# A change to a kernel

A Trainium2 kernel in raw Bass. Each change is traced through the code before it is run; then its result is given, and at the end why.

## The inputs

The reference program's inputs, by name, type and shape:

~~~text
x: float32 [16, 3, 256, 256]
txt: float32 [16, 512, 256]
L0_attn_Wq: float32 [256, 256]
L0_attn_Wk: float32 [256, 256]
L0_attn_Wv: float32 [256, 256]
L0_attn_Wo: float32 [256, 256]
L0_ffn_w_gate: float32 [704, 256]
L0_ffn_w_up: float32 [704, 256]
L0_ffn_w_down: float32 [256, 704]
~~~

## The kernel

This version passes the check below. Parts that the changes do not touch are left out, as marked.

~~~python
from contextlib import ExitStack
import concourse.bass as bass
from concourse import mybir
F32 = mybir.dt.float32
F16 = mybir.dt.float16
BF16 = mybir.dt.bfloat16
U16 = mybir.dt.uint16
U32 = mybir.dt.uint32
ALU = mybir.AluOpType
ACT = mybir.ActivationFunctionType
AX = mybir.AxisListType
P = 128
TILES = 6
PAIRS = TILES // 2
D = 256
KT = D // P
S = TILES * P
IMG_TOKENS = 2 * P
CH = 3
ROWS = 4
PADW = D + 2
INNER = 704
# ... lines 23 to 26 left out
BLK = 16
PBLK = 2 * D // BLK
FBLK = INNER // BLK
# ... lines 30 to 33 left out
GRID_MAX = 6.0
SCALE_MIN = 1e-12
TIE_DOWN = 1.0 + 2.0 ** -22
MAGIC = 96.0
# ... lines 38 to 43 stand in the diff
    N = B * PAIRS
    with ExitStack() as ctx:
        def sb(name, shape, dt=F32):
            return ctx.enter_context(nc.sbuf_tensor(name, shape, dt))
        def ps(name, shape):
            return ctx.enter_context(nc.psum_tensor(name, shape, F32))
        def sem(name):
            return ctx.enter_context(nc.semaphore(name))
# ... lines 52 to 54 left out
        half_pow = sb("half_pow", [P, 2])
        img = sb("img", [P, CH, ROWS, D])
        vsum = sb("vsum", [P, CH, 2, D])
        smooth = sb("smooth", [P, CH, 2, PADW])
# ... lines 59 to 65 stand in the diff
        var = sb("var", [P, 4, 2])
        rstd = sb("rstd", [P, 2])
        xn = sb("xn", [P, 2, D])
        xnT = sb("xnT", [P, 2, 2, KT, S], F16)
        yT = sb("yT", [P, 2, 2, KT, S], F16)
        vo = sb("vo", [P, 2, 2, TILES, D], F16)
        negmax = sb("negmax", [P, 2])
        rowsum = sb("rowsum", [P, 2])
        rinv = sb("rinv", [P, 2])
        prob = sb("prob", [P, 2, S])
        probT = sb("probT", [P, 2, 2, S], F16)
        h1 = sb("h1", [P, 2, TILES, D])
        stats2 = sb("stats2", [P, 2, 6])
        mean2 = sb("mean2", [P, 2])
        var2 = sb("var2", [P, 4, 2])
        rstd2 = sb("rstd2", [P, 2])
        pair_x = sb("pair_x", [P, 2 * D])
        pair_v = sb("pair_v", [P, 2 * D])
        pair_r = sb("pair_r", [P, 3, 2 * D], BF16)
        pair_s = sb("pair_s", [P, 4, PBLK])
        xqT = sb("xqT", [P, PAIRS, 2, 2, KT, P], F16)
        gated = sb("gated", [P, 2, INNER])
        ffn_v = sb("ffn_v", [P, 2, INNER])
        ffn_r = sb("ffn_r", [P, 3, INNER], BF16)
        ffn_s = sb("ffn_s", [P, 2, 5, FBLK])
        row_s = sb("row_s", [P, 2, 2])
        down_s = sb("down_s", [P, 2])
        hqT = sb("hqT", [P, 2, KC, P], F16)
        res = sb("res", [P, PAIRS, 2, D])
        qk = sb("qk", [P, 2, KT, D], F16)
        vw = sb("vw", [P, 2, KT, D], F16)
        gT = sb("gT", [P, 2, KT, INNER], F16)
        uT = sb("uT", [P, 2, KT, INNER], F16)
        dT = sb("dT", [P, 2, KC, D], F16)
        w_size = sb("w_size", [P, 5, 2])
# ... lines 101 to 103 left out
        w_in = sb("w_in", [P, 4, KT, D])
        stage = sb("stage", [P, 4, KT * D])
# ... lines 106 to 109 left out
        wscale = sb("wscale", [P, 4, WGRP * D // BLK])
# ... lines 111 to 119 left out
        text_loaded = [sem("text_loaded_a"), sem("text_loaded_b")]
        out_stored = [sem(f"out_stored_{q}") for q in range(PAIRS)]
# ... lines 122 to 132 left out
        w_rounded = sem("w_rounded")
# ... lines 134 to 137 left out
        hsum_ready = sem("hsum_ready")
        grad_x = sem("grad_x")
        grad_y = sem("grad_y")
        grad_scale = sem("grad_scale")
# ... lines 142 to 147 stand in the diff
        xn_ready = sem("xn_ready")
        xn_turned = sem("xn_turned")
        xn_hi = sem("xn_hi")
        xn_lo = sem("xn_lo")
# ... lines 152 to 165 left out
        attn_taken = sem("attn_taken")
        ln2_var = sem("ln2_var")
        ln2_rstd = sem("ln2_rstd")
        pair_scaled = sem("pair_scaled")
        pair_arg = sem("pair_arg")
        pair_rounded = sem("pair_rounded")
        pair_quantised = sem("pair_quantised")
# ... lines 173 to 177 left out
        gated_ready = sem("gated_ready")
        ffn_scaled = sem("ffn_scaled")
        ffn_arg = sem("ffn_arg")
        ffn_rounded = sem("ffn_rounded")
# ... lines 182 to 189 left out
        vec_step = sem("vec_step")
        def there(J, off, n=N):
            return not isinstance(J, int) or 0 <= J + off < n
        def has_batch(b):
            return not isinstance(b, int) or 0 <= b < B
        FIRST = -5
        LOOP0 = PAIRS * 2
        TURNS = (N - 4 - LOOP0) // (PAIRS * 2)
        LOOP1 = LOOP0 + TURNS * PAIRS * 2
        END = N + 5
        def run(eng, slot, between=None, around=None):
            for J in range(FIRST, LOOP0):
                slot(J, J // PAIRS, J % PAIRS, J // PAIRS % 2)
                if between and 0 <= J < 3:
                    between(J)
            with eng.Fori(0, TURNS) as turn_no:
                if around:
                    around(turn_no)
                for k in range(2 * PAIRS):
                    slot(turn_no * (2 * PAIRS) + (LOOP0 + k), turn_no * 2 + (LOOP0 + k) // PAIRS,
                         (LOOP0 + k) % PAIRS, (LOOP0 + k) // PAIRS % 2)
            if around:
                around(None)
            for J in range(LOOP1, END):
                slot(J, J // PAIRS, J % PAIRS, J // PAIRS % 2)
        def batch_of(b, j, off):
            return b + (j + off) // PAIRS, (j + off) // PAIRS % 2
        WEIGHTS = ((WROWS, WGRP * D), (WROWS, WGRP * D), (P, KT * INNER))
# ... lines 218 to 220 left out
        def _(sp):
# ... lines 222 to 229 left out
            for n, w in enumerate((Wq, Wk, Wv, Wo)):
# ... lines 231 to 238 left out
            def slot(J, b, j, par):
                if isinstance(J, int) and J == -2:
                    sp.wait_ge(w_product, 2)
                    load_ffn_weight(0)
                part = (j + 1) % PAIRS
                if part < 2 and there(J, 4):
                    bt, dp = batch_of(b, j, 4)
                    if there(J, 1):
                        sp.wait_ge(ln1_var, J + 1 + 1)
                    if there(J, -1):
                        sp.wait_ge(attn_taken, 2 * (J - 1) + 2)
                    sp.dma_start(h[:, (par + dp) % 2, 2 + 2 * part:4 + 2 * part, :],
                                 txt[bt].rearrange("(p r) d -> p r d", p=P)[:, 2 * part:2 * part + 2, :])\
                        .then_inc(text_loaded[part], 16)
                if j == 0 and has_batch(b + 2):
# ... lines 254 to 257 left out
                if there(J, -4):
                    bo, _ = batch_of(b, j, -4)
                    q = (j - 4) % PAIRS
# ... lines 261 to 265 left out
            for q in range(PAIRS):
                sp.wait_ge(out_stored[q], 16 * B)
        @block.gpsimd
        def _(pool):
# ... lines 270 to 273 left out
            nc.gpsimd.memset(half_pow[:], -0.5)
            nc.gpsimd.memset(ones[:], 1.0)
            pool.wait_ge(pool_step, 2)
            nc.gpsimd.tensor_scalar(neg_ident[:], ident[:], -1.0, 0.0, ALU.mult, ALU.add).then_inc(consts_ready, 1)
            def times_blocks(o, a, s):
                n = s.shape[-1]
                return nc.gpsimd.tensor_tensor(o.rearrange("p (n k) -> p n k", k=BLK),
                                               a.rearrange("p (n k) -> p n k", k=BLK),
                                               s.unsqueeze(2).broadcast_to([o.shape[0], n, BLK]), ALU.mult)
            def ffn_weight(n):
                parts, cols = WEIGHTS[n]
                w, s = wbuf[0:parts, 0:cols], wscale[0:parts, :, 0:cols // BLK]
                pool.wait_ge(w_scaled, n + 1)
                times_blocks(w, w, s[:, 3]).then_inc(w_arg, 1)
                pool.wait_ge(w_rounded, n + 1)
                times_blocks(w, wr[0:parts, 0, 0:cols], s[:, 1]).then_inc(w_quantised, 1)
            def ffn_arg_of(f, t):
                pool.wait_ge(ffn_scaled, 2 * f + t + 1)
                times_blocks(ffn_v[:, t], gated[:, t], ffn_s[:, t, 3]).then_inc(ffn_arg, 1)
            def ffn_value_of(f, t):
                pool.wait_ge(ffn_rounded, 2 * f + t + 1)
                times_blocks(ffn_v[:, t], ffn_r[:, 2], ffn_s[:, t, 4]).then_inc(ffn_quantised, 1)
# ... lines 296 to 333 stand in the diff
                if j == 2 and has_batch(b + 2):
                    bs = b + 2
                    pool.wait_ge(smooth_ready, bs + 1)
                    if not isinstance(bs, int) or bs > 0:
# ... lines 338 to 344 stand in the diff
        def _(act):
            for n in range(TURN_A):
                act.wait_ge(w_turned, n + 1)
                nc.scalar.copy(wT[:, n].rearrange("p k n -> p (k n)"), turn[:, 0, :]).then_inc(w_hi, 1)
# ... lines 349 to 362 left out
            def turned_copy(dst, src, ready, n, done):
                act.wait_ge(ready, n)
                nc.scalar.copy(dst, src).then_inc(done, 1)
            def slot(J, b, j, par):
                def exp(t):
                    act.wait_ge(max_ready, 2 * J + t + 1)
                    nc.scalar.activation(prob[:, t, :], prob[:, t, :], ACT.Exp, bias=negmax[:, t:t + 1], scale=-1.0,
                                         accum_out=rowsum[:, t:t + 1]).then_inc(exp_ready, 1)
                def silu(t, a):
                    f = J - 3
                    act.wait_ge(gate_up_ready, 4 * f + 2 * t + a + 1)
                    if a == 0 and (not isinstance(f, int) or f > 0):
# ... lines 375 to 380 stand in the diff
                if there(J, -4):
                    turned_copy(hq[1], turn_flat, hq_rest, 2 * (J - 4) + 1, hq_lo)
                if there(J, 0):
                    exp(0)
                if there(J, -2):
                    turned_copy(xqT[:, (j - 2) % PAIRS, 0].rearrange("p a k t -> p (a k t)"), turn[:, 0, :],
                                xq_turned, J - 2 + 1, xq_hi)
# ... lines 388 to 399 stand in the diff
                    turned_copy(yT[:, dp, 0, :, tok], rows[:, 1, :].rearrange("p (k t) -> p k t", k=KT),
                                y_ready, J + 3 + 1, y_hi)
                    turned_copy(vo[:, dp, 0, 2 * prep:2 * prep + 2].rearrange("p a n -> p (a n)"), rows[:, 0, :],
                                vo_ready, J + 3 + 1, vo_hi)
                if there(J, 0):
# ... lines 405 to 410 stand in the diff
                if there(J, -3):
                    silu(1, 0)
                if there(J, 0):
# ... lines 414 to 423 stand in the diff
                    act.wait_ge(square_sum, b + 1 + 1)
                    nc.scalar.activation(grad[:, 0], grad[:, 0], ACT.Sqrt).then_inc(rooted, 1)
            run(act, slot, ffn_weight)
        @block.tensor
        def _(pe):
# ... lines 429 to 434 left out
            def flip(src, dst, first):
                return nc.tensor.matmul(dst, src, ident[0:src.shape[0], 0:src.shape[0]], start=first, stop=True,
                                        is_transpose=True, skip_group_check=True)
            def flip_row(src, starts):
                for c, s in enumerate(starts):
                    last = flip(src[:, s:s + P], turn_flat[:, c * P:(c + 1) * P], c % 4 == 0)
# ... lines 441 to 457 left out
            for n, (lhs, rhs) in enumerate(((wT[:, 0], wT[:, 1]), (wT[:, 2], w_in[:, 3]))):
                for k in range(KT):
                    for m in range(KT):
                        last = mm(rows[:, n, k * D:(k + 1) * D], lhs[:, m, k * P:(k + 1) * P], rhs[:, m, :],
# ... lines 462 to 469 left out
            def ffn_weight(n):
# ... lines 471 to 474 left out
                for k in range(KT):
                    if k:
                        pe.wait_ge(w_lo, 2 + n * KT + k)
                    if n < 2:
                        for g in range(WGRP):
                            last = flip(wbuf[0:parts, g * D + k * P:g * D + (k + 1) * P],
# ... lines 481 to 487 left out
            def slot(J, b, j, par):
                def energies(t):
# ... lines 490 to 492 left out
                    else:
                        pe.wait_ge(y_lo, J - j + PAIRS)
                        if not isinstance(J, int) or J > 0:
                            pe.wait_ge(max_ready, 2 * J)
                    for bank, (lo_, hi_) in enumerate(((0, 512), (512, S))):
                        for k in range(KT):
                            last = mm3(energy[:, bank, 0:hi_ - lo_],
                                       [yT[:, par, q, k, tile * P:(tile + 1) * P] for q in range(2)],
                                       [xnT[:, par, q, k, lo_:hi_] for q in range(2)], k == 0, k == KT - 1)
# ... lines 502 to 512 left out
                def attend(a, ap, t, bank):
                    pe.wait_ge(prob_lo, 2 * a + t + 1)
                    for i in range(TILES):
                        last = mm3(rows[:, bank, 0:D], [probT[:, t, q, i * P:(i + 1) * P] for q in range(2)],
# ... lines 517 to 530 left out
                def turn_hq(f, t):
                    pe.wait_ge(ffn_quantised, 2 * f + t + 1)
                    flip_row(ffn_v[:, t], CHUNKS).then_inc(hq_turned, 1)
# ... lines 534 to 536 left out
                def down(f, t, bank):
# ... lines 538 to 542 left out
                prep, dp = PREP[j], 1 - par
# ... lines 544 to 558 left out
                if there(J, -2):
                    pe.wait_ge(pair_quantised, J - 2 + 1)
# ... lines 561 to 565 left out
                if there(J, 3):
                    pe.wait_ge(xn_ready, J + 3 + 1)
                    if there(J, 2):
                        pe.wait_ge(xn_lo, J + 3)
                    for k in range(KT):
                        for a in range(2):
                            i = k * 2 + a
                            last = flip(xn[:, a, k * P:(k + 1) * P], turn[:, 1, i * P:(i + 1) * P], i == 0)
                    last.then_inc(xn_turned, 1)
                if there(J, 0):
                    energies(1)
                if there(J, -4):
                    if there(J, -1):
                        pe.wait_ge(attn_taken, 2 * (J - 1) + 1)
                    else:
                        pe.wait_ge(down_taken, 2 * (J - 5) + 1)
                    down(J - 4, 0, 0)
# ... lines 583 to 591 left out
                if there(J, 3):
                    pe.wait_ge(xn_lo, J + 3 + 1)
                    if there(J, -1):
                        pe.wait_ge(attn_taken, 2 * (J - 1) + 2)
                    elif there(J, 2):
                        pe.wait_ge(y_lo, J + 3)
                    for m in range(KT):
                        for k in range(KT):
                            last = mm3(rows[:, 1, m * D:(m + 1) * D],
                                       [qk[:, q, k, m * P:(m + 1) * P] for q in range(2)],
                                       [xnT[:, dp, q, k, prep * D:(prep + 1) * D] for q in range(2)],
# ... lines 603 to 606 left out
                    elif there(J, -1):
                        pe.wait_ge(attn_taken, 2 * (J - 1) + 1)
                    elif there(J, 2):
                        pe.wait_ge(vo_lo, J + 3)
                    for a in range(2):
                        tile = 2 * prep + a
                        for k in range(KT):
                            last = mm3(rows[:, 0, a * D:(a + 1) * D],
                                       [xnT[:, dp, q, k, tile * P:(tile + 1) * P] for q in range(2)],
# ... lines 616 to 628 left out
                if there(J, -4):
                    if there(J, 3):
                        pe.wait_ge(y_lo, J + 3 + 1)
                    elif there(J, -1):
                        pe.wait_ge(attn_taken, 2 * (J - 1) + 2)
                    else:
                        pe.wait_ge(down_taken, 2 * (J - 5) + 2)
                    down(J - 4, 1, 1)
# ... lines 637 to 640 left out
                if there(J, 0):
# ... lines 642 to 646 left out
                    if not isinstance(J, int) or J - j >= 0:
                        pe.wait_ge(vo_lo, J - j + PAIRS)
                    attend(J, par, 0, 0)
# ... lines 650 to 657 left out
        @block.vector
        def _(dve):
            step = [0, 0, 0]
# ... lines 661 to 691 stand in the diff
                nc.vector.tensor_tensor(dst, src, hi, ALU.subtract).then_inc(done, 1)
            def size_of(n, parts):
                nc.vector.tensor_scalar(diag[0:parts, 0:parts], ident[0:parts, 0:parts], wmax[0:parts, 0:1], None,
                                        ALU.mult).then_inc(w_diag, 1)
                dve.wait_ge(w_spread, n + 1)
                tick(nc.vector.tensor_reduce(wmax[:, 1:2], turn[:, 0, 0:parts], AX.X, ALU.max))
                settle()
                tick(nc.vector.tensor_scalar(w_size[:, n, 0:1].bitcast(U32), wmax[:, 1:2].bitcast(U32), EXP_BITS,
                                             None, ALU.bitwise_and))
                settle()
                tick(nc.vector.tensor_scalar(w_size[:, n, 0:1], w_size[:, n, 0:1], TINY, None, ALU.max))
                settle()
                tick(nc.vector.reciprocal(w_size[:, n, 1:2], w_size[:, n, 0:1]))
            nc.vector.memset(img[:], 0.0).then_inc(zeros_ready, 1)
            nc.vector.memset(smooth[:], 0.0).then_inc(zeros_ready, 1)
            nc.vector.memset(vdiff[:], 0.0).then_inc(zeros_ready, 1)
            dve.wait_ge(zeros_ready, 3)
            dve.wait_ge(consts_ready, 1)
            for n, w in enumerate((qk, vw)):
                dve.wait_ge(w_copied, n + 1)
                tick(nc.vector.tensor_reduce(wmax[:, 0:1], wprod, AX.X, ALU.max, apply_absolute_value=True))
                settle()
                size_of(n, P)
                settle()
                hi = w[:, 0].rearrange("p k n -> p (k n)")
                tick(nc.vector.tensor_scalar(hi, wprod, w_size[:, n, 1:2], None, ALU.mult))
                settle()
                nc.vector.scalar_tensor_tensor(w[:, 1].rearrange("p k n -> p (k n)"), wprod, w_size[:, n, 1:2],
                                               hi, ALU.mult, ALU.subtract).then_inc(w_lo, 1)
            tick(nc.vector.tensor_scalar(neg_qk[:], w_size[:, 0, 0:1], -SCALE, None, ALU.mult))
            def ffn_weight(n):
# ... lines 723 to 743 stand in the diff
                        w2 = (gT, uT)[n]
                        lo_part(w2[:, 1, k].rearrange("p (a b) -> p a b", a=2), turn[:, :, 0:HALF],
                                w2[:, 0, k].rearrange("p (a b) -> p a b", a=2), w_hi, at, w_lo)
                    else:
                        lo_part(dT[:, 1, :, k * P:(k + 1) * P], turn_flat.rearrange("p (c n) -> p c n", c=KC),
                                dT[:, 0, :, k * P:(k + 1) * P], w_hi, at, w_lo)
                if n == 2:
# ... lines 751 to 770 stand in the diff
                def row_max(t):
                    dve.wait_ge(energy_ready, 2 * J + t + 1)
                    if prev:
                        dve.wait_ge(prob_turned, 2 * (J - 1) + t + 1)
                    nc.vector.tensor_scalar(prob[:, t, :], energy_flat, neg_qk[:, 0:1], None, ALU.mult, ALU.min,
                                            accum_out=negmax[:, t:t + 1]).then_inc(max_ready, 1)
                def residual(a, t, bank):
                    ab, _ = (par, 0) if a is J else ((par if j else 1 - par), 0)
                    q = j if a is J else (j - 1) % PAIRS
                    dve.wait_ge(attended, 2 * a + t + 1)
                    nc.vector.scalar_tensor_tensor(h1[:, ab, 2 * q + t, :], rows[:, bank, 0:D], rinv[:, t:t + 1],
                                                   h[:, ab, 2 * q + t, :], ALU.mult, ALU.add).then_inc(attn_taken, 1)
                def gate(f, t, a):
                    dve.wait_ge(silu_ready, 4 * f + 2 * t + a + 1)
                    g = gated[:, t, a * HALF:(a + 1) * HALF]
                    nc.vector.scalar_tensor_tensor(g, gu[:, 1, 0:HALF], w_size[:, 3, 0:1], g, ALU.mult, ALU.mult)\
# ... lines 787 to 803 stand in the diff
                    bf, fp = batch_of(b, j, -4)
                    dve.wait_ge(down_ready, 2 * f + t + 1)
                    if t == 0 and there(J, -7):
                        dve.wait_ge(out_stored[q], 16 * bf)
# ... lines 808 to 969 stand in the diff
                    assert step[1] == STEPS_TURN or STEPS_TURN == 0
                    step[0] = step[2] + TURNS * STEPS_TURN
                else:
                    step[2] = step[0] + step[1]
                    step[0] = step[2] + turn_no * STEPS_TURN
                step[1] = 0
# ... lines 976 to 979 left out
def kernel(**inputs):
# ... lines 981 to 990 left out
    for i, (shape, dtype) in enumerate(_OUTS):
# ... lines 992 to 996 left out
~~~

## The check

Each version is built for the chip and then run in the instruction-level simulator with its race detector on. The run must end, and the outputs must be finite and agree with the reference within bounds. A version can fail by a data race, a semaphore race, a deadlock, NaN or inf, wrong values, a read of memory that it has not written, or a refusal by the build. The simulator fills memory that was never written with NaN and refuses most reads of bytes that still belong to an earlier tile. The race detector takes semaphore waits and drains, with what follows from them, as order. Queue order serves between TensorE's matmuls and transposes, except in the row-tile case below; on another engine it does not order a compute instruction's write after an earlier compute instruction's read, whatever the distance. It also counts as data races, when nothing orders them, two engines on one PSUM bank and 32-partition quadrant, reads included; two matmuls from different row tiles of one tiling mode into one bank and quadrant; and two Pool instructions in which different Q7 cores both read or both write the same 16 partitions, the cores being counted from each operand's start partition. A wait on an engine's compute instruction covers its earlier compute instructions. Most reads of SBUF or PSUM bytes last written under another tensor's name are refused, padding included.

## Change 1, to the kernel above

~~~diff
--- before.py
+++ after.py
@@ -38,6 +38,7 @@
 EXP_HI = 0x7F80
 EXP_BITS = 0x7F800000
 TINY = 1e-30
+SIZE_DOWN = 2.0 ** -12
 PREP = [1, 2, 0]
 def early_fusion_kernel(nc, x, txt, Wq, Wk, Wv, Wo, w_gate, w_up, w_down, out):
     B = x.shape[0]
@@ -59,7 +60,7 @@
         vdiff = sb("vdiff", [P, CH, 2, PADW])
         hsum = sb("hsum", [P, CH, 2, D])
         grad = sb("grad", [P, 2, CH, 2, D])
-        gmax = sb("gmax", [P, 2])
+        grad_size = sb("grad_size", [P, 4])
         h = sb("h", [P, 2, TILES, D])
         stats = sb("stats", [P, 2, 6])
         mean = sb("mean", [P, 2])
@@ -142,6 +143,8 @@
         squared = sem("squared")
         square_sum = sem("square_sum")
         rooted = sem("rooted")
+        channel_sum = sem("channel_sum")
+        grad_abs = sem("grad_abs")
         image_tokens = sem("image_tokens")
         ln1_var = sem("ln1_var")
         ln1_rstd = sem("ln1_rstd")
@@ -296,38 +299,40 @@
             def slot(J, b, j, par):
                 if there(J, -4):
                     ffn_arg_of(J - 4, 1)
+                if j == 1 and has_batch(b + 1):
+                    pool.wait_ge(rooted, b + 1 + 1)
+                    nc.gpsimd.tensor_tensor(grad[:, 0, 0], grad[:, 0, 0], grad[:, 0, 1], ALU.add)\
+                        .then_inc(channel_sum, 1)
+                    pool.wait_ge(channel_sum, 2 * (b + 1) + 1)
+                    nc.gpsimd.tensor_tensor(grad[:, 0, 0], grad[:, 0, 0], grad[:, 0, 2], ALU.add)\
+                        .then_inc(channel_sum, 1)
+                if there(J, -4):
+                    ffn_value_of(J - 4, 1)
                 if there(J, -1):
                     pool.wait_ge(ln2_var, J - 1 + 1)
                     nc.gpsimd.tensor_tensor(rstd2[:], var2[:, 3], half_pow[:], ALU.pow).then_inc(ln2_rstd, 1)
-                if there(J, -4):
-                    ffn_value_of(J - 4, 1)
-                if there(J, -1):
-                    pool.wait_ge(pair_scaled, J - 1 + 1)
-                    times_blocks(pair_v[:], pair_x[:], pair_s[:, 3]).then_inc(pair_arg, 1)
+                if there(J, 4):
+                    pool.wait_ge(ln1_var, J + 4 + 1)
+                    nc.gpsimd.tensor_tensor(rstd[:], var[:, 3], half_pow[:], ALU.pow).then_inc(ln1_rstd, 1)
                 if j == 1 and has_batch(b + 2):
                     bs = b + 2
                     pool.wait_ge(img_loaded, 48 * bs + 48)
                     if not isinstance(bs, int) or bs > 0:
-                        pool.wait_ge(grad_scale, bs)
+                        pool.wait_ge(grad_y, bs)
                     else:
                         pool.wait_ge(zeros_ready, 3)
                     nc.gpsimd.tensor_tensor(vsum[:], img[:, :, 0:2, :], img[:, :, 2:4, :], ALU.add)\
                         .then_inc(vsum_ready, 1)
-                if there(J, -1):
-                    pool.wait_ge(pair_rounded, J - 1 + 1)
-                    times_blocks(pair_v[:], pair_r[:, 2], pair_s[:, 1]).then_inc(pair_quantised, 1)
-                if there(J, 4):
-                    pool.wait_ge(ln1_var, J + 4 + 1)
-                    nc.gpsimd.tensor_tensor(rstd[:], var[:, 3], half_pow[:], ALU.pow).then_inc(ln1_rstd, 1)
-                if j == 0 and has_batch(b + 1):
-                    pool.wait_ge(squared, b + 1 + 1)
-                    nc.gpsimd.tensor_tensor(grad[:, 0], grad[:, 0], grad[:, 1], ALU.add).then_inc(square_sum, 1)
                 if j == 2 and has_batch(b + 2):
                     pool.wait_ge(vdiff_ready, b + 2 + 1)
                     nc.gpsimd.tensor_tensor(hsum[:], vdiff[:, :, :, 0:D], vdiff[:, :, :, 2:PADW], ALU.add)\
                         .then_inc(hsum_ready, 1)
-                if there(J, -3):
-                    ffn_arg_of(J - 3, 0)
+                if there(J, -1):
+                    pool.wait_ge(pair_scaled, J - 1 + 1)
+                    times_blocks(pair_v[:], pair_x[:], pair_s[:, 3]).then_inc(pair_arg, 1)
+                if j == 0 and has_batch(b + 1):
+                    pool.wait_ge(squared, 2 * (b + 1) + 2)
+                    nc.gpsimd.tensor_tensor(grad[:, 0], grad[:, 0], grad[:, 1], ALU.add).then_inc(square_sum, 1)
                 if j == 1 and has_batch(b + 2):
                     nc.gpsimd.tensor_tensor(vdiff[:, :, :, 1:D + 1], img[:, :, 2:4, :], img[:, :, 0:2, :],
                                             ALU.subtract).then_inc(vdiff_ready, 1)
@@ -338,7 +343,11 @@
                         pool.wait_ge(image_tokens, bs)
                     nc.gpsimd.tensor_tensor(grad[:, 0], smooth[:, :, :, 2:PADW], smooth[:, :, :, 0:D],
                                             ALU.subtract).then_inc(grad_x, 1)
+                if there(J, -1):
+                    pool.wait_ge(pair_rounded, J - 1 + 1)
+                    times_blocks(pair_v[:], pair_r[:, 2], pair_s[:, 1]).then_inc(pair_quantised, 1)
                 if there(J, -3):
+                    ffn_arg_of(J - 3, 0)
                     ffn_value_of(J - 3, 0)
             run(pool, slot, ffn_weight)
         @block.scalar
@@ -375,6 +384,10 @@
                         act.wait_ge(ffn_arg, 2 * (f - 1) + t + 1)
                     nc.scalar.activation(gated[:, t, a * HALF:(a + 1) * HALF], gu[:, 0, 0:HALF], ACT.Silu,
                                          scale=w_size[:, 2, 0:1]).then_inc(silu_ready, 1)
+                def square(g):
+                    act.wait_ge(grad_scale, b + 1 + 1)
+                    nc.scalar.activation(grad[:, g], grad[:, g], ACT.Square, scale=grad_size[:, 3:4])\
+                        .then_inc(squared, 1)
                 hq = [hqT[:, part].rearrange("p k t -> p (k t)") for part in range(2)]
                 prep, dp = PREP[j], 1 - par
                 tok = slice(prep * 2 * P, (prep + 1) * 2 * P)
@@ -388,12 +401,21 @@
                 if there(J, 3):
                     turned_copy(xnT[:, dp, 0, :, tok], turn[:, 1, :].rearrange("p (k t) -> p k t", k=KT),
                                 xn_turned, J + 3 + 1, xn_hi)
+                if j == 0 and has_batch(b + 1):
+                    for g, made in enumerate((grad_x, grad_y)):
+                        act.wait_ge(made, b + 1 + 1)
+                        if g:
+                            act.wait_ge(grad_abs, 2 * (b + 1) + 1)
+                        nc.scalar.activation(smooth[:, :, :, 1:D + 1], grad[:, g], ACT.Abs, scale=SIZE_DOWN,
+                                             accum_out=grad_size[:, g:g + 1]).then_inc(grad_abs, 1)
                 if there(J, 0):
                     exp(1)
                 if there(J, -4):
                     turned_copy(hq[0], turn_flat, hq_turned, 2 * (J - 4) + 2, hq_hi)
                 if there(J, -3):
                     silu(0, 0)
+                if j == 0 and has_batch(b + 1):
+                    square(0)
                 if there(J, -4):
                     turned_copy(hq[1], turn_flat, hq_rest, 2 * (J - 4) + 2, hq_lo)
                 if there(J, 3):
@@ -405,6 +427,8 @@
                     turned_copy(probT[:, 0, 0], turn_flat, prob_turned, 2 * J + 1, prob_hi)
                 if there(J, -3):
                     silu(0, 1)
+                if j == 0 and has_batch(b + 1):
+                    square(1)
                 if there(J, 0):
                     turned_copy(probT[:, 0, 1], turn_flat, prob_rest, 2 * J + 1, prob_lo)
                     turned_copy(probT[:, 1, 0], turn_flat, prob_turned, 2 * J + 2, prob_hi)
@@ -414,10 +438,6 @@
                     turned_copy(probT[:, 1, 1], turn_flat, prob_rest, 2 * J + 2, prob_lo)
                 if there(J, -3):
                     silu(1, 1)
-                if j == 2 and has_batch(b + 2):
-                    act.wait_ge(grad_scale, b + 2 + 1)
-                    flat = grad[:, :].rearrange("p a c r w -> p (a c r w)")
-                    nc.scalar.activation(flat, flat, ACT.Square, scale=gmax[:, 1:2]).then_inc(squared, 1)
                 if there(J, -3):
                     turned_copy(hq[0], turn_flat, hq_turned, 2 * (J - 3) + 1, hq_hi)
                 if j == 0 and has_batch(b + 1):
@@ -661,31 +681,35 @@
             def tick(ins):
                 ins.then_inc(vec_step, 1)
                 step[1] += 1
+                return step_now()
+            def step_now():
                 return step[0] + step[1]
             def settle(mark=None):
-                dve.wait_ge(vec_step, step[0] + step[1] if mark is None else mark)
+                dve.wait_ge(vec_step, step_now() if mark is None else mark)
             def block_max(src, s):
-                tick(nc.vector.tensor_reduce(s, src.rearrange("p (n k) -> p n k", k=BLK), AX.X, ALU.max,
-                                             apply_absolute_value=True))
-            def block_scales(s):
-                settle()
-                tick(nc.vector.tensor_scalar(s[:, 2], s[:, 0], TIE_DOWN / GRID_MAX, SCALE_MIN, ALU.mult, ALU.max))
+                return tick(nc.vector.tensor_reduce(s, src.rearrange("p (n k) -> p n k", k=BLK), AX.X, ALU.max,
+                                                    apply_absolute_value=True))
+            def block_scales(s, mark):
+                settle(mark)
+                down = tick(nc.vector.tensor_scalar(s[:, 2], s[:, 0], TIE_DOWN / GRID_MAX, SCALE_MIN, ALU.mult,
+                                                    ALU.max))
                 tick(nc.vector.tensor_scalar(s[:, 1], s[:, 0], 1.0 / GRID_MAX, SCALE_MIN, ALU.mult, ALU.max))
+                return down
             def upper_half(v, r):
                 upper = v.bitcast(U16).rearrange("p (n two) -> p n two", two=2)[:, :, 1]
-                tick(nc.vector.tensor_scalar(r[:, 0].bitcast(U16), upper, 1, None, ALU.bitwise_or))
-            def exponent(r):
-                settle()
-                tick(nc.vector.tensor_scalar(r[:, 1].bitcast(U16), r[:, 0].bitcast(U16), EXP_HI, None,
-                                             ALU.bitwise_and))
-            def rounding_constant(r):
-                settle()
-                tick(nc.vector.tensor_scalar(r[:, 1], r[:, 1], 1.0, MAGIC, ALU.max, ALU.mult))
-            def add_constant(r):
-                settle()
-                tick(nc.vector.tensor_tensor(r[:, 0], r[:, 0], r[:, 1], ALU.add))
-            def grid_value(r, into=2):
-                settle()
+                return tick(nc.vector.tensor_scalar(r[:, 0].bitcast(U16), upper, 1, None, ALU.bitwise_or))
+            def exponent(r, mark):
+                settle(mark)
+                return tick(nc.vector.tensor_scalar(r[:, 1].bitcast(U16), r[:, 0].bitcast(U16), EXP_HI, None,
+                                                    ALU.bitwise_and))
+            def rounding_constant(r, mark):
+                settle(mark)
+                return tick(nc.vector.tensor_scalar(r[:, 1], r[:, 1], 1.0, MAGIC, ALU.max, ALU.mult))
+            def add_constant(r, mark):
+                settle(mark)
+                return tick(nc.vector.tensor_tensor(r[:, 0], r[:, 0], r[:, 1], ALU.add))
+            def grid_value(r, mark, into=2):
+                settle(mark)
                 return nc.vector.tensor_tensor(r[:, into], r[:, 0], r[:, 1], ALU.subtract)
             def lo_part(dst, src, hi, ready, n, done):
                 dve.wait_ge(ready, n)
@@ -723,21 +747,19 @@
                 parts, cols = WEIGHTS[n]
                 w, s, r = wbuf[0:parts, 0:cols], wscale[0:parts, :, 0:cols // BLK], wr[0:parts, :, 0:cols]
                 dve.wait_ge(ffn_w_loaded, 16 * (n + 1))
-                block_max(w, s[:, 0])
-                settle()
+                mark = block_max(w, s[:, 0])
+                settle(mark)
                 tick(nc.vector.tensor_reduce(wmax[0:parts, 0:1], s[:, 0], AX.X, ALU.max))
                 settle()
                 size_of(2 + n, parts)
-                block_scales(s)
+                block_scales(s, mark)
                 settle()
                 tick(nc.vector.tensor_scalar(s[:, 1], s[:, 1], w_size[0:parts, 2 + n, 1:2], None, ALU.mult))
                 nc.vector.reciprocal(s[:, 3], s[:, 2]).then_inc(w_scaled, 1)
                 dve.wait_ge(w_arg, n + 1)
-                upper_half(w, r)
-                exponent(r)
-                rounding_constant(r)
-                add_constant(r)
-                grid_value(r, 0).then_inc(w_rounded, 1)
+                mark = exponent(r, upper_half(w, r))
+                mark = add_constant(r, rounding_constant(r, mark))
+                grid_value(r, mark, 0).then_inc(w_rounded, 1)
                 for k in range(KT):
                     at = TURN_A + n * KT + k + 1
                     if n < 2:
@@ -751,20 +773,22 @@
                     dve.wait_ge(w_lo, 2 + 3 * KT)
                     for part in range(2):
                         nc.vector.memset(dT[0:OVERLAP, part, KC - 1, :], 0.0).then_inc(zeros_ready, 1)
-            def half_moments(st, v):
-                settle()
-                tick(nc.vector.tensor_tensor(v[:, 0], st[:, :, 1], st[:, :, 4], ALU.add))
-                tick(nc.vector.tensor_tensor(v[:, 1], st[:, :, 1], st[:, :, 4], ALU.subtract))
-                tick(nc.vector.tensor_tensor(v[:, 2], st[:, :, 2], st[:, :, 5], ALU.add))
-            def mean_and_gap(m, v):
-                settle()
+            def half_moments(st, v, mark):
+                settle(mark)
+                return (tick(nc.vector.tensor_tensor(v[:, 1], st[:, :, 1], st[:, :, 4], ALU.subtract)),
+                        tick(nc.vector.tensor_tensor(v[:, 0], st[:, :, 1], st[:, :, 4], ALU.add)),
+                        tick(nc.vector.tensor_tensor(v[:, 2], st[:, :, 2], st[:, :, 5], ALU.add)))
+            def mean_and_gap(m, v, marks):
+                settle(marks[0])
+                tick(nc.vector.tensor_tensor(v[:, 1], v[:, 1], v[:, 1], ALU.mult))
+                settle(marks[1])
                 tick(nc.vector.tensor_scalar(m[:], v[:, 0], 0.5, None, ALU.mult))
-                tick(nc.vector.tensor_tensor(v[:, 1], v[:, 1], v[:, 1], ALU.mult))
-            def sum_squares(v):
-                settle()
-                tick(nc.vector.scalar_tensor_tensor(v[:, 2], v[:, 1], D / 4.0, v[:, 2], ALU.mult, ALU.add))
-            def var_eps(v, done):
-                settle()
+                return step_now()
+            def sum_squares(v, mark):
+                settle(mark)
+                return tick(nc.vector.scalar_tensor_tensor(v[:, 2], v[:, 1], D / 4.0, v[:, 2], ALU.mult, ALU.add))
+            def var_eps(v, mark, done):
+                settle(mark)
                 nc.vector.tensor_scalar(v[:, 3], v[:, 2], 1.0 / D, EPS, ALU.mult, ALU.add).then_inc(done, 1)
             def slot(J, b, j, par):
                 att, prev, ffn, old = there(J, 0), there(J, -1), there(J, -3), there(J, -4)
@@ -787,17 +811,19 @@
                         .then_inc(gated_ready, 1)
                 def hidden_max(f, t):
                     dve.wait_ge(gated_ready, 4 * f + 2 * t + 2)
-                    block_max(gated[:, t], ffn_s[:, t, 0])
-                def hidden_scales(f, t):
+                    return block_max(gated[:, t], ffn_s[:, t, 0])
+                def hidden_scales(f, t, mark):
                     s = ffn_s[:, t]
-                    block_scales(s)
-                    settle()
+                    down = block_scales(s, mark)
+                    plain = step_now()
+                    settle(down)
                     nc.vector.reciprocal(s[:, 3], s[:, 2]).then_inc(ffn_scaled, 1)
-                    tick(nc.vector.tensor_reduce(row_s[:, t, 0:1], s[:, 1], AX.X, ALU.max))
-                    settle()
-                    tick(nc.vector.reciprocal(row_s[:, t, 1:2], row_s[:, t, 0:1]))
+                    settle(plain)
+                    largest = tick(nc.vector.tensor_reduce(row_s[:, t, 0:1], s[:, 1], AX.X, ALU.max))
+                    settle(largest)
+                    inverse = tick(nc.vector.reciprocal(row_s[:, t, 1:2], row_s[:, t, 0:1]))
                     tick(nc.vector.tensor_tensor(down_s[:, t:t + 1], row_s[:, t, 0:1], w_size[:, 4, 0:1], ALU.mult))
-                    settle()
+                    settle(inverse)
                     tick(nc.vector.tensor_scalar(s[:, 4], s[:, 1], row_s[:, t, 1:2], None, ALU.mult))
                 def finish(f, t, bank):
                     q = (j - 4) % PAIRS
@@ -808,162 +834,169 @@
                     nc.vector.scalar_tensor_tensor(res[:, q, t, :], rows[:, bank, 0:D], down_s[:, t:t + 1],
                                                    h1[:, (par + fp) % 2, 2 * q + t, :], ALU.mult, ALU.add)\
                         .then_inc(down_taken, 1)
+                pq, pp = (j - 1) % PAIRS, par if j else 1 - par
+                prep, dp = PREP[j], 1 - par
+                tok = slice(prep * 2 * P, (prep + 1) * 2 * P)
+                lb, ldp = batch_of(b, j, 4)
+                lpar, lpart = (par + ldp) % 2, (j + 1) % PAIRS
+                lq = PREP[lpart]
+                later = there(J, 4)
+                def normalise(t):
+                    ins = nc.vector.tensor_scalar(xn[:, t, :], h[:, lpar, 2 * lq + t, :], mean[:, t:t + 1],
+                                                  rstd[:, t:t + 1], ALU.subtract, ALU.mult)
+                    if t:
+                        ins.then_inc(xn_ready, 1)
+                    else:
+                        tick(ins)
                 if old:
                     gate(J - 4, 1, 1)
-                    hidden_max(J - 4, 1)
+                    mark = hidden_max(J - 4, 1)
                 if att:
                     row_max(0)
                 if old:
-                    hidden_scales(J - 4, 1)
+                    hidden_scales(J - 4, 1, mark)
                 if prev:
                     residual(J - 1, 1, 1)
-                pq = (j - 1) % PAIRS
-                pp = par if j else 1 - par
-                if prev:
-                    dve.wait_ge(attn_taken, 2 * (J - 1) + 2)
-                    for t in range(2):
-                        tick(nc.vector.bn_stats(stats2[:, t, :], h1[:, pp, 2 * pq + t, :]))
                 if there(J, -2):
                     q = (j - 2) % PAIRS
                     lo_part(xqT[:, q, 1].rearrange("p a k t -> p (a k t)"), turn[:, 0, :],
                             xqT[:, q, 0].rearrange("p a k t -> p (a k t)"), xq_hi, J - 2 + 1, xq_lo)
-                prep, dp = PREP[j], 1 - par
-                tok = slice(prep * 2 * P, (prep + 1) * 2 * P)
+                if prev:
+                    dve.wait_ge(attn_taken, 2 * (J - 1) + 2)
+                    for t in range(2):
+                        moments = tick(nc.vector.bn_stats(stats2[:, t, :], h1[:, pp, 2 * pq + t, :]))
                 if there(J, 3):
                     lo_part(xnT[:, dp, 1, :, tok], turn[:, 1, :].rearrange("p (k t) -> p k t", k=KT),
                             xnT[:, dp, 0, :, tok], xn_hi, J + 3 + 1, xn_lo)
                 if old:
                     dve.wait_ge(ffn_arg, 2 * (J - 4) + 2)
                     dve.wait_ge(ffn_quantised, 2 * (J - 4) + 1)
-                    upper_half(ffn_v[:, 1], ffn_r)
-                if prev:
-                    half_moments(stats2, var2)
+                    mark = upper_half(ffn_v[:, 1], ffn_r)
+                if prev:
+                    moments = half_moments(stats2, var2, moments)
                 if old:
-                    exponent(ffn_r)
-                if prev:
-                    mean_and_gap(mean2, var2)
+                    mark = exponent(ffn_r, mark)
+                if prev:
+                    moments = mean_and_gap(mean2, var2, moments)
                 if old:
-                    rounding_constant(ffn_r)
-                if prev:
-                    sum_squares(var2)
+                    mark = rounding_constant(ffn_r, mark)
+                if prev:
+                    moments = sum_squares(var2, moments)
                 if old:
-                    add_constant(ffn_r)
-                if prev:
-                    var_eps(var2, ln2_var)
+                    mark = add_constant(ffn_r, mark)
+                if prev:
+                    var_eps(var2, moments, ln2_var)
                 if old:
-                    grid_value(ffn_r).then_inc(ffn_rounded, 1)
+                    grid_value(ffn_r, mark).then_inc(ffn_rounded, 1)
                 if att:
                     row_max(1)
+                if j == 1 and has_batch(b + 1):
+                    dve.wait_ge(channel_sum, 2 * (b + 1) + 2)
+                    nc.vector.tensor_scalar(h[:, 1 - par, 0:2, :], grad[:, 0, 0], grad_size[:, 2:3], None, ALU.mult)\
+                        .then_inc(image_tokens, 1)
+                if later:
+                    if lpart < 2:
+                        dve.wait_ge(text_loaded[lpart], 16 * lb + 16)
+                    else:
+                        dve.wait_ge(image_tokens, lb + 1)
+                    for t in range(2):
+                        moments = tick(nc.vector.bn_stats(stats[:, t, :], h[:, lpar, 2 * lq + t, :]))
                 if old:
                     finish(J - 4, 0, 0)
+                if later:
+                    moments = half_moments(stats, var, moments)
+                    moments = mean_and_gap(mean, var, moments)
                 if prev:
                     dve.wait_ge(ln2_rstd, J - 1 + 1)
                     for t in range(2):
-                        tick(nc.vector.tensor_scalar(pair_x[:, t * D:(t + 1) * D], h1[:, pp, 2 * pq + t, :],
-                                                     mean2[:, t:t + 1], rstd2[:, t:t + 1],
-                                                     ALU.subtract, ALU.mult))
-                    settle()
-                    block_max(pair_x[:], pair_s[:, 0])
+                        mark = tick(nc.vector.tensor_scalar(pair_x[:, t * D:(t + 1) * D], h1[:, pp, 2 * pq + t, :],
+                                                            mean2[:, t:t + 1], rstd2[:, t:t + 1],
+                                                            ALU.subtract, ALU.mult))
+                if later:
+                    moments = sum_squares(var, moments)
+                if prev:
+                    settle(mark)
+                    mark = block_max(pair_x[:], pair_s[:, 0])
+                if later:
+                    var_eps(var, moments, ln1_var)
                 if att:
                     dve.wait_ge(exp_ready, 2 * J + 2)
                     if prev:
                         dve.wait_ge(attn_taken, 2 * (J - 1) + 2)
-                    tick(nc.vector.reciprocal(rinv[:], rowsum[:]))
-                if prev:
-                    block_scales(pair_s)
-                    settle()
+                    sums = tick(nc.vector.reciprocal(rinv[:], rowsum[:]))
+                if prev:
+                    down = block_scales(pair_s, mark)
+                    settle(down)
                     if there(J, -2):
                         dve.wait_ge(xq_turned, J - 2 + 1)
                     nc.vector.reciprocal(pair_s[:, 3], pair_s[:, 2]).then_inc(pair_scaled, 1)
                 if att:
+                    settle(sums)
+                    tick(nc.vector.tensor_scalar(rinv[:], rinv[:], w_size[:, 1, 0:1], None, ALU.mult))
+                if j == 0 and has_batch(b + 1):
+                    dve.wait_ge(grad_abs, 2 * (b + 1) + 2)
+                    tick(nc.vector.tensor_tensor(grad_size[:, 2:3], grad_size[:, 0:1], grad_size[:, 1:2], ALU.add))
                     settle()
-                    tick(nc.vector.tensor_scalar(rinv[:], rinv[:], w_size[:, 1, 0:1], None, ALU.mult))
+                    tick(nc.vector.tensor_scalar(grad_size[:, 2:3], grad_size[:, 2:3], TINY, None, ALU.max))
+                    settle()
+                    nc.vector.reciprocal(grad_size[:, 3:4], grad_size[:, 2:3]).then_inc(grad_scale, 1)
                 if ffn:
                     gate(J - 3, 0, 0)
                 if j == 1 and has_batch(b + 2):
                     dve.wait_ge(vsum_ready, b + 2 + 1)
                     nc.vector.scalar_tensor_tensor(smooth[:, :, :, 1:D + 1], img[:, :, 1:3, :], 2.0, vsum[:],
                                                    ALU.mult, ALU.add).then_inc(smooth_ready, 1)
+                if j == 2 and has_batch(b + 2):
+                    bs = b + 2
+                    dve.wait_ge(hsum_ready, bs + 1)
+                    if not isinstance(bs, int) or bs > 0:
+                        dve.wait_ge(square_sum, bs)
+                    nc.vector.scalar_tensor_tensor(grad[:, 1], vdiff[:, :, :, 1:D + 1], 2.0, hsum[:],
+                                                   ALU.mult, ALU.add).then_inc(grad_y, 1)
                 if prev:
                     dve.wait_ge(pair_arg, J - 1 + 1)
-                    upper_half(pair_v[:], pair_r)
-                    exponent(pair_r)
-                    rounding_constant(pair_r)
-                    add_constant(pair_r)
-                    grid_value(pair_r).then_inc(pair_rounded, 1)
+                    mark = upper_half(pair_v[:], pair_r)
                 if there(J, 3):
                     lo_part(yT[:, dp, 1, :, tok], rows[:, 1, :].rearrange("p (k t) -> p k t", k=KT),
                             yT[:, dp, 0, :, tok], y_hi, J + 3 + 1, y_lo)
+                if prev:
+                    mark = exponent(pair_r, mark)
+                if there(J, 3):
                     lo_part(vo[:, dp, 1, 2 * prep:2 * prep + 2].rearrange("p a n -> p (a n)"), rows[:, 0, :],
                             vo[:, dp, 0, 2 * prep:2 * prep + 2].rearrange("p a n -> p (a n)"),
                             vo_hi, J + 3 + 1, vo_lo)
-                if j == 1 and has_batch(b + 1):
-                    dve.wait_ge(rooted, b + 1 + 1)
-                    tick(nc.vector.tensor_tensor(grad[:, 0, 0], grad[:, 0, 0], grad[:, 0, 1], ALU.add))
-                    settle()
-                    tick(nc.vector.tensor_tensor(grad[:, 0, 0], grad[:, 0, 0], grad[:, 0, 2], ALU.add))
-                    settle()
-                    nc.vector.tensor_scalar(h[:, 1 - par, 0:2, :], grad[:, 0, 0], gmax[:, 0:1], None, ALU.mult)\
-                        .then_inc(image_tokens, 1)
+                if prev:
+                    mark = rounding_constant(pair_r, mark)
+                if later:
+                    dve.wait_ge(ln1_rstd, J + 4 + 1)
+                    if there(J, 3):
+                        dve.wait_ge(xn_turned, J + 3 + 1)
+                    normalise(0)
+                if prev:
+                    mark = add_constant(pair_r, mark)
+                if later:
+                    normalise(1)
+                if prev:
+                    grid_value(pair_r, mark).then_inc(pair_rounded, 1)
                 if ffn:
                     gate(J - 3, 0, 1)
-                    hidden_max(J - 3, 0)
-                    hidden_scales(J - 3, 0)
-                if there(J, 4):
-                    lb, ldp = batch_of(b, j, 4)
-                    lpar = (par + ldp) % 2
-                    part = (j + 1) % PAIRS
-                    lq = PREP[part]
-                    if part < 2:
-                        dve.wait_ge(text_loaded[part], 16 * lb + 16)
-                    else:
-                        dve.wait_ge(image_tokens, lb + 1)
-                    for t in range(2):
-                        tick(nc.vector.bn_stats(stats[:, t, :], h[:, lpar, 2 * lq + t, :]))
-                    half_moments(stats, var)
-                    mean_and_gap(mean, var)
-                    sum_squares(var)
-                    var_eps(var, ln1_var)
+                    hidden_scales(J - 3, 0, hidden_max(J - 3, 0))
+                if old:
+                    finish(J - 4, 1, 1)
                 if ffn:
                     dve.wait_ge(ffn_arg, 2 * (J - 3) + 1)
                     if old:
                         dve.wait_ge(ffn_quantised, 2 * (J - 4) + 2)
-                    upper_half(ffn_v[:, 0], ffn_r)
-                    exponent(ffn_r)
-                    rounding_constant(ffn_r)
-                    add_constant(ffn_r)
-                    grid_value(ffn_r).then_inc(ffn_rounded, 1)
-                if old:
-                    finish(J - 4, 1, 1)
-                if there(J, 4):
-                    dve.wait_ge(ln1_rstd, J + 4 + 1)
-                    if there(J, 3):
-                        dve.wait_ge(xn_turned, J + 3 + 1)
-                    for t in range(2):
-                        ins = nc.vector.tensor_scalar(xn[:, t, :], h[:, lpar, 2 * lq + t, :], mean[:, t:t + 1],
-                                                      rstd[:, t:t + 1], ALU.subtract, ALU.mult)
-                        if t:
-                            ins.then_inc(xn_ready, 1)
-                        else:
-                            tick(ins)
-                if ffn:
+                    mark = upper_half(ffn_v[:, 0], ffn_r)
+                    mark = exponent(ffn_r, mark)
+                    mark = rounding_constant(ffn_r, mark)
                     gate(J - 3, 1, 0)
-                if j == 2 and has_batch(b + 2):
-                    bs = b + 2
-                    dve.wait_ge(hsum_ready, bs + 1)
-                    nc.vector.scalar_tensor_tensor(grad[:, 1], vdiff[:, :, :, 1:D + 1], 2.0, hsum[:],
-                                                   ALU.mult, ALU.add).then_inc(grad_y, 1)
-                    dve.wait_ge(grad_x, bs + 1)
-                    dve.wait_ge(grad_y, bs + 1)
-                    tick(nc.vector.tensor_reduce(gmax[:, 0:1], grad[:, :].rearrange("p a c r w -> p (a c r w)"),
-                                                 AX.X, ALU.max, apply_absolute_value=True))
-                    settle()
-                    tick(nc.vector.tensor_scalar(gmax[:, 0:1], gmax[:, 0:1], TINY, None, ALU.max))
-                    settle()
-                    nc.vector.reciprocal(gmax[:, 1:2], gmax[:, 0:1]).then_inc(grad_scale, 1)
+                    mark = add_constant(ffn_r, mark)
                 if att:
                     residual(J, 0, 0)
-            STEPS_TURN = 308
+                if ffn:
+                    grid_value(ffn_r, mark).then_inc(ffn_rounded, 1)
+            STEPS_TURN = 304
             def around(turn_no):
                 if turn_no is None:
                     print("steps in a turn", step[1])
~~~

### Trace

1. Hunks in order.
 - `SIZE_DOWN = 2**-12` is added. `gmax [P,2]` becomes `grad_size [P,4]`. Semaphores `channel_sum` and `grad_abs` are added.
 - Pool slot is reordered. The channel sums move here from Vector, `vsum` waits `grad_y` instead of `grad_scale`, and `squared` is now two per batch.
 - Scalar adds two Abs passes with accumulators, writing into `smooth[..., 1:D+1]`. The square is split in two and moves from j=2 to the next j=0.
 - Vector helpers return and take marks. The moments are reordered and the slot is interleaved differently. Scale-making moves to j=0. `STEPS_TURN` goes 308 to 304.

2. Count of ticks per steady slot, in code order.
 - `hidden_max` plus `hidden_scales` for t=1 give 7, and `bn_stats` on `h1` gives 2.
 - The ffn chain (4) and LN2 moments (3+2+1) give 10.
 - LN1 gives 2+3+2+1 = 8. `pair_x` and its block max give 3.
 - `rinv` twice and `block_scales` give 4. The pair chain gives 4, `normalise(0)` 1, the second hidden block 7, the last ffn chain 4.
 - The sum is 50, times 6 is 300. The j=0 block ticks twice per batch, two batches a turn: 304. The constant and the assert hold. The old extra four per turn were the channel sums.

3. Do the narrower marks leave a read unordered?
 - `half_moments` ticks `v[:,1]`, `v[:,0]`, `v[:,2]`. `mean_and_gap` settles on the first before squaring and on the second before `m`. It returns `step_now()`, so `sum_squares` waits past the square and `v[:,2]`.
 - `settle(inverse)` does not cover `down_s`. `finish(J-4,1,1)` reads column 1 after `exponent(ffn_r, mark)`, whose mark is later. Column 0 is followed by the next ffn chain's settles before the next slot's `finish`.
 - `s[:,4]` is read by Pool after `ffn_rounded`, a later Vector instruction.

4. Is scaled `rinv` ordered before `residual(J,0,0)`?
 - With `prev`, `exponent(pair_r, mark)` settles on a later tick.
 - At J=0 there is no `prev`, and `ln1_var` now precedes the `rinv` multiply. The j=0 block's bare `settle()` comes after it and covers it when batch 1 exists. The layout with `LOOP0 = 6` and `TURNS` presumes more than one batch.

5. Lifetime of `smooth`.
 - Pool reads it for `grad_x` at j=2. Abs g=0 at the next j=0 waits `grad_x >= b+2`; g=1 waits `grad_y`, and `grad_abs >= 2(b+1)+1` orders the two scratch writes.
 - Vector rewrites it at j=1, having waited `grad_abs >= 2(b+1)+2` at j=0. The edge columns stay at the initial zeros, and the rewrite covers exactly 1:D+1.

6. Lifetime of `grad`.
 - Abs reads, then `square(g)` writes in place on Scalar. The order comes through `grad_scale >= b+2`, which Vector raises after both Abs.
 - Pool's sum waits `squared >= 2(b+1)+2`; Sqrt waits `square_sum`; Pool's channel sums wait `rooted`, the second also `channel_sum >= 2(b+1)+1`; Vector waits +2. The Trainium skill warns that consecutive Pool instructions are no barrier; this semaphore separates them.
 - The next `grad_x` waits `image_tokens`. The next `grad_y` waits `square_sum >= bs`, which orders it after Pool's read of `grad[:,1]`.

7. Removed `grad_scale` wait at `vsum`: which readers did it protect? The old `vsum` was read by the smooth step and `vdiff`, `hsum` by `grad_y`. `grad_y >= bs` is raised by a Vector instruction later than all of them, and that instruction waited `hsum_ready`, covering Pool's own read of `vdiff`.

8. `grad_size` columns.
 - Columns 0 and 1 are written by accumulators. Their reader, Vector's add, precedes the `grad_scale` that Scalar waited on.
 - Column 2 is rewritten at j=0, after the previous j=1 read. That read raises `image_tokens`, and Vector waits `image_tokens >= lb+1` in that slot because lpart = 2.
 - Column 3 is rewritten after `squared`, `rooted` and `channel_sum`, the last of which Vector waited on.

9. Values. The two sums cover 3072 elements, so the size is 0.75 of the mean magnitude. A single peak is at most 4096 after scaling, and its square about 1.7e7. All-zero rows give `TINY`, a reciprocal near 1e30 and a product of 0. Multiplying back by column 2 undoes the scale exactly in form. Operands are SBUF fp32 with [P,1] pointers, legal on each engine. The Trainium skill on ScalarE places abs in every table set.

10. Prologue. J=-5 (b=-2, j=1) makes `vsum` for batch 0; J=-4 makes `grad_x` and `grad_y`. J=-3 runs Abs and squares with counts 1 and 2. J=-2 waits `channel_sum >= 2`, writes `h[:,0,0:2]`, then takes LN1 for J+4=2, batch 0. The write precedes its first read, with `image_tokens >= 1`. In steady state this overwrites pair 0 of batch b-1, whose `h` rows were read by a residual already covered by `attn_taken`.

11. Can j=0 or j=1 cycle?
 - Abs precedes `exp(1)` on Scalar, and Vector waits `exp_ready` before `grad_abs`. `square(0)` follows `silu(0,0)`, while `grad_scale` is issued before `gate(J-3,0,0)`.
 - Pool waits `squared` after issuing `pair_arg`, so Vector reaches `y_lo`, `vo_lo` and `gate(J-3,0,1)`. `square(1)` needs `silu(0,1)`, which the Vector side does not withhold.
 - At j=1 Pool raises `ffn_arg(J-4,1)` before waiting `rooted`, issued at the end of Scalar's j=0 slot.
 - LN1: `ln1_var` is before `pair_scaled` on Vector, matching Pool's order.

12. Vector's last `grid_value` now follows `residual(J,0,0)`. Would TensorE turn that hidden half before `attend(J,par,0,0)`? The placement of `turn_hq(J-3,0)` is in left-out lines. Scalar copies it only after both prob halves and `silu(1,1)`, which fits a turn late in the slot. No printed line shows a cycle.

13. Moved xn and pair buffers. `normalise` keeps `ln1_rstd` and `xn_turned`. `pair_s[:,1]` is rewritten after Vector's `xq_hi` wait, which follows Pool's read through the TensorE flip. `ffn_r` reuse keeps both `ffn_quantised` waits.

14. No fault follows from the printed lines. The riskiest new access is Abs writing `smooth`, closed by the `grad_x`, `grad_y` and `grad_abs` waits. The remaining doubt is the unseen TensorE order of step 12. The forecast is a pass.

Verdict before the run: it passes the check (chance of passing: 80 in 100).

### Result

The version passed the check.

## Why change 1 passed

A near version failed with a data race:

~~~text
RaceCondition: Single-core race (core 0)
READ(ffn_s) without proper synchronization with prior op WRITE(ffn_s) which is DVE instruction #904, but this READ is only synchronized with DVE instructions through #903.
Prior Instruction I-7277 : DVE TensorReduce wait:S[gated_ready]>=R[DVE_tmp_7272] out=[dt.float32@ffn_s_set+220:[[440, 128], [1, 44]]] in=[dt.float32@gated_set+704:[[1408, 128], [16, 44], [1, 16]]] op=AluOpType.max axis=AxisListType.X apply_absolute_value=True  update:S[vec_step]++1
[cut]
~~~

From that version to this one:

~~~diff
--- before.py
+++ after.py
@@ -997,5 +997,5 @@
                 if ffn:
                     grid_value(ffn_r, mark).then_inc(ffn_rounded, 1)
-            STEPS_TURN = 0
+            STEPS_TURN = 304
             def around(turn_no):
                 if turn_no is None:
~~~

Vector orders its own reads by waiting for a running count on `vec_step`. Inside the `Fori` that count is `step_now()`, with base `step[0] = step[2] + turn_no * STEPS_TURN`, so `STEPS_TURN` must equal the ticks of one turn. The change removes the two channel-sum ticks per batch. A steady slot has 50 ticks, six slots 300, and the two j=0 blocks add 2 each: 304, which `STEPS_TURN = 304` states.

The near version differs only in `STEPS_TURN = 0`, which the assert admits through `or STEPS_TURN == 0`. From the second turn on, each mark then repeats a first-turn count that `vec_step` has already passed, so `settle` holds nothing.

The message names the write: `ffn_s_set+220` is `ffn_s[:, 1, 0]`, and `gated_set+704` is `gated[:, 1]`, so it is `block_max` in `hidden_max(J - 4, 1)`. The read is likely `block_scales` after `settle(mark)`; cover through #903 likely comes from the `gated_ready` wait on the preceding gate.

The rule comes from the code and the message: a count wait orders only what that count reaches. The VectorE page adds that the DRAIN makes no same-engine read-after-write safe. Harm on a chip from the near version: not run.

The trace in hindsight. Step 2 decided it: its sum of 50 per slot, 300 per turn plus 4, recounts to 304, and the four ticks lost from 308 are the channel sums. Step 14 calls the `smooth` write the riskiest access; the near version shows the turn constant to be another tight place, which step 2 had closed. Step 12 rested on left-out TensorE lines, and step 13 partly so for the flip behind `xq_hi`. The pass settles the open order in step 12 for the simulator: no deadlock arose. It also leaves the J=0 order of step 4 without a race in the checked run.

To carry over. When a change adds or removes counted instructions in a hardware loop whose waits use a base of turn number times a per-turn constant, recount the ticks of a whole turn, and check whether the assert lets a wrong constant such as 0 through.
